# A change to a kernel

A Trainium2 kernel in raw Bass. Each change is traced through the code before it is run; then its result is given, and at the end why.

## The inputs

From the reference program:

~~~python
kernel_name = 'mk_xattn_ffn_d2_seqx_r8_b5e570'
~~~

The reference program's inputs, by name, type and shape:

~~~text
x: float32 [8, 256, 128]
ctx_768: float32 [8, 256, 96]
mask_BxS2_bk0: bool [8, 256]
L0_xattn_ln_x_g: float32 [96]
L0_xattn_ln_x_b: float32 [96]
L0_xattn_ln_l_g: float32 [128]
L0_xattn_ln_l_b: float32 [128]
L0_xattn_qn_g: float32 [64]
L0_xattn_kn_g: float32 [64]
L0_xattn_Wq: float32 [128, 128]
L0_xattn_Wkv: float32 [256, 96]
L0_xattn_Wlkv: float32 [256, 128]
L0_xattn_Wo: float32 [128, 128]
L0_xattn_bo: float32 [128]
L0_ffn_wqkv: float32 [2, 128, 1536]
L0_ffn_q_scale: float32 [2, 64]
L0_ffn_k_scale: float32 [2, 64]
L0_ffn_wo: float32 [2, 512, 128]
L0_ffn_ln_g: float32 [2, 128]
L0_ffn_ln_b: float32 [2, 128]
L0_ffn_w1: float32 [2, 128, 682]
L0_ffn_b1: float32 [2, 682]
L0_ffn_w2: float32 [2, 341, 128]
L0_ffn_b2: float32 [2, 128]
L1_xattn_Wq: float32 [128, 512]
L1_xattn_Wk: float32 [96, 512]
L1_xattn_Wv: float32 [96, 512]
L1_xattn_Wo: float32 [512, 128]
L1_xattn_bo: float32 [128]
L1_ffn_clip_x: float32 [1]
L1_ffn_clip_down: float32 [1]
L1_ffn_w_gate: float32 [352, 128]
L1_ffn_w_up: float32 [352, 128]
L1_ffn_w_down: float32 [128, 352]
~~~

## The kernel

This version passes the check below. Parts that the changes do not touch are left out, as marked.

~~~python
from contextlib import ExitStack
import numpy as np
import concourse.bass as bass
from concourse import mybir
from concourse.alu_op_type import AluOpType as ALU
ACT = mybir.ActivationFunctionType
AXX = mybir.AxisListType.X
F32 = mybir.dt.float32
BF16 = mybir.dt.bfloat16
U8 = mybir.dt.uint8
U32 = mybir.dt.uint32
P = 128
B, S, D, DC = 8, 256, 128, 96
T = B * S // P
DH = 64
HA = 2
H = 8
INNER = H * DH
WINDOW = 64
HID = int(D * 4 * 2 / 3)
# ... lines 21 to 26 stand in the diff
N_CONST = 10
A_LOADS = 13
QCH = [(0, 128), (128, 128), (256, IQ - 256)]
# ... lines 30 to 37 stand in the diff
TAIL = {k: [n for s in v for n in s if n[0].isupper()] for k, v in PIECES.items()}
PER_BATCH = {k: len(FRONT[k]) + len(TAIL[k]) for k in PIECES}
assert all(len(FRONT[k]) % 2 == 0 and len(TAIL[k]) % 2 == 0 for k in PIECES)
UNIT_BASE = {"A": 0, "B": B * UNITS["A"], "C": B * UNITS["A"] + DEPTH * B * UNITS["B"]}
PIECE_BASE = {"A": 0, "B": B * PER_BATCH["A"], "C": B * (PER_BATCH["A"] + DEPTH * PER_BATCH["B"])}
def unit_base(ph, layer):
    return UNIT_BASE[ph] + layer * (B * UNITS["B"]) if ph == "B" else UNIT_BASE[ph]
def piece_turn(ph, layer, where, b, name):
    half = PIECE_BASE[ph] // 2
    if ph == "B":
        half = layer * (B * PER_BATCH["B"] // 2) + half
    nf, n = len(FRONT[ph]), PER_BATCH[ph]
    if where == "front":
        at, names = 0, FRONT[ph]
    elif where == "first":
        at, names = nf, FRONT[ph]
    elif where == "tail":
        at, names = B * n - len(TAIL[ph]), TAIL[ph]
    else:
        at = 2 * nf - n
        names = TAIL[ph] if where == "last" else [m for s in PIECES[ph] for m in s]
        half = b * (n // 2) + half
    k = names.index(name)
    return k % 2, half + (at + k - k % 2) // 2
def pieces_before(ph, layer, where, b):
    half = PIECE_BASE[ph] // 2
    if ph == "B":
        half = layer * (B * PER_BATCH["B"] // 2) + half
    if where == "first":
        return half + len(FRONT[ph]) // 2
    return b * (PER_BATCH[ph] // 2) + half + (2 * len(FRONT[ph]) - PER_BATCH[ph]) // 2
def pieces_of(ph, slot, where):
    return [n for n in PIECES[ph][slot]
            if (where != "first" or n[0].islower()) and (where != "last" or n[0].isupper())]
def unit(ph, s):
    if ph == "A":
# ... lines 74 to 81 left out
def over_batches(eng, body):
    body(0, 0, "first")
    with eng.Fori(0, (B - 2) // 2) as i:
        body(i * 2 + 1, 1, "mid")
        body(i * 2 + 2, 0, "mid")
# ... lines 87 to 90 left out
def program(nc, t_in, out):
    sems = {}
    def sem(name):
        if name not in sems:
            sems[name] = ctx.enter_context(nc.semaphore(name))
        return sems[name]
    def wait_apart(eng, *waits):
        for which, value in waits:
            eng.wait_ge(which, value)
        eng.sem_inc(sem("apart"), 1)
    with ExitStack() as ctx:
        def sb(name, shape, dt=F32):
            return ctx.enter_context(nc.sbuf_tensor(name, shape, dt))
        PS = ctx.enter_context(nc.psum_tensor("PS", [P, 8, 512], F32))
        SB, TB, OB, FB = 0, 2, 4, 6
        x = sb("x", [P, T, D])
        y = sb("y", [P, T, D])
        xy = sb("xy", [P, T, D])
        big = sb("big", [P, 3 * T * P])
        hq = big[:].rearrange("p (c t) -> p c t", c=3)
        lat = big[:, 0:T * D].rearrange("p (t d) -> p t d", t=T)
        qT = big[:, T * D:T * D + 8 * S].rearrange("p (a c s) -> p a c s", a=2, c=4)
        kT = big[:, T * D + 8 * S:T * D + 16 * S].rearrange("p (a c s) -> p a c s", a=2, c=4)
        hh2 = big[:, 0:3 * 512].rearrange("p (c t) -> p c t", c=3)
        ctxs = sb("ctxs", [P, T, DC])
        ctxT = sb("ctxT", [DC, B, S])
        mv = sb("mv", [P, T, 2])
        rstd = sb("rstd", [P, T])
        mvl = sb("mvl", [P, T, 2])
        rstdl = sb("rstdl", [P, T])
        mvc = sb("mvc", [P, T, 2])
        rstdc = sb("rstdc", [P, T])
        bst = sb("bst", [P, T, 6])
        bst2 = sb("bst2", [P, T, 6])
        ltmp = sb("ltmp", [P, T])
        neghalf = sb("neghalf", [P, T])
# ... lines 127 to 204 left out
        wsc = sb("wsc", [P, 8])
        winv = sb("winv", [P, 8])
        gus = sb("gus", [P, 8])
        diag = sb("diag", [P, P])
        dsc = sb("dsc", [P, D])
        qt = sb("qt", [P, 2, 512])
        zqb = sb("zqb", [P, 512], BF16)
        zqT = sb("zqT", [P, 512], BF16)
        hqb = sb("hqb", [P, 3, 512], BF16)
        am = sb("am", [P, T])
        am2 = sb("am2", [P, 12])
        sc = sb("sc", [P, 16])
        clips = sb("clips", [P, 2])
        yout = sb("yout", [P, 2, 4, D])
        qTf, kTf = qT.rearrange("p a c s -> p a (c s)"), kT.rearrange("p a c s -> p a (c s)")
        def psb(k):
            return PS[:, k, :].bitcast(BF16)
        full, free = [sem("piece_full0"), sem("piece_full1")], [sem("piece_free0"), sem("piece_free1")]
        def scores_at(ph, s, n=None):
            return PS[:, SB + s % 2, 0:n or 512]
        def probs(ph, s):
            if ph == "B" and s >= 2:
                return pz[:, s % 2, :, WINDOW:S], pz[:, s % 2].rearrange("p n k -> p (n k)")
            return pb[:, s % 2, :], pb[:, s % 2, :]
        block = ctx.enter_context(nc.Block())
        @block.sync
        def _(sp):
            def load(dst, src, name):
                sp.dma_start(dst, src).then_inc(sem(name), 16)
            def row(a):
# ... lines 235 to 242 stand in the diff
            load(wcA[:], t_in["WkvT"], "ld_A")
            load(woA[:], t_in["WoT"], "ld_A")
            load(boA[:], row(t_in["L0_xattn_bo"]).broadcast_to([P, D]), "ld_A")
            load(colA[:, 0:1], col(t_in["L0_xattn_ln_l_g"]), "ld_A")
            load(colA[:, 1:2], col(t_in["L0_xattn_ln_l_b"]), "ld_A")
            load(colA[0:DC, 2:3], col(t_in["L0_xattn_ln_x_g"]), "ld_A")
            load(colA[0:DC, 3:4], col(t_in["L0_xattn_ln_x_b"]), "ld_A")
# ... lines 250 to 255 stand in the diff
            load(shift_m[:], t_in["shift_m"], "ld_B0")
            load(carry_m[:], t_in["carry_m"], "ld_B0")
            def load_wo(dst, src, name):
                for m in range(2):
                    for r in range(2):
                        pair = src[(4 * m + 2 * r) * DH:(4 * m + 2 * r + 2) * DH]
                        load(dst[r * DH:(r + 1) * DH, 2 * m:2 * m + 2], pair.rearrange("(e d) n -> d e n", e=2), name)
            def later_loads():
                load(ctxT[:], t_in["ctxT"], "ld_C")
                load(wqC[:], t_in["L1_xattn_Wq"], "ld_C")
                load(wkC[:], t_in["L1_xattn_Wk"], "ld_C")
                load(wvC[:], t_in["L1_xattn_Wv"], "ld_C")
                load_wo(woC, t_in["L1_xattn_Wo"], "ld_C")
                load(boC[:], row(t_in["L1_xattn_bo"]).broadcast_to([P, D]), "ld_C")
                sp.wait_ge(sem("const"), N_CONST)
                for k, name in enumerate(("L1_ffn_w_gate", "L1_ffn_w_up")):
                    load(wgu[:, k, 0:2, :], t_in[name][0:256].rearrange("(c p) n -> p c n", p=P), "ld_D")
                    load(wgu[0:IQ - 256, k, 2, :], t_in[name][256:IQ], "ld_D")
                load(wdn[:], t_in["L1_ffn_w_down"], "ld_D")
                load(clips[:, 0:1], t_in["L1_ffn_clip_x"].rearrange("(o n) -> o n", o=1).broadcast_to([P, 1]), "ld_D")
                load(clips[:, 1:2], t_in["L1_ffn_clip_down"].rearrange("(o n) -> o n", o=1).broadcast_to([P, 1]), "ld_D")
            def attention_weights(layer):
                load(wqkv[:], t_in["L0_ffn_wqkv"][layer], "ld_wqkv")
                load_wo(woB, t_in["L0_ffn_wo"][layer], "ld_wqkv")
                load(qkg[:, 0, :], t_in["L0_ffn_q_scale"][layer:layer + 1, :].broadcast_to([P, DH]), "ld_wqkv")
                load(qkg[:, 1, :], t_in["L0_ffn_k_scale"][layer:layer + 1, :].broadcast_to([P, DH]), "ld_wqkv")
            def ffn_weights(layer):
                load(w1[:], t_in["L0_ffn_w1"][layer], "ld_w12")
                load(w2[:, 0:2, :], t_in["L0_ffn_w2"][layer, 0:256].rearrange("(c p) n -> p c n", p=P), "ld_w12")
                load(w2[0:HID - 256, 2, :], t_in["L0_ffn_w2"][layer, 256:HID], "ld_w12")
                for g in range(2):
                    for c, (c0, m) in enumerate(HCH):
# ... lines 288 to 299 left out
                attention_weights(layer)
                sp.wait_ge(sem("y_ready"), layer * B + B)
                ffn_weights(layer)
            with sp.Fori(0, 4) as g:
                sp.wait_ge(sem("y_out"), g + 1)
                sp.dma_start(out[bass.ds(g * 2, 2)].rearrange("b (j p) d -> p (b j) d", p=P),
                             x[:, bass.ds(g * 4, 4), :]).then_inc(sem("stored"), 16)
            sp.wait_ge(sem("stored"), 4 * 16)
        @block.gpsimd
        def _(pool):
            tt, ts = nc.gpsimd.tensor_tensor, nc.gpsimd.tensor_scalar
            for m in (ident, identb, ones, onesb, neghalf):
                nc.gpsimd.memset(m[:], 0.0 if m is ident or m is identb else -0.5 if m is neghalf else 1.0) \
                    .then_inc(sem("const0"), 1)
            pool.wait_ge(sem("const0"), 5)
            for m in (ident, identb):
                nc.gpsimd.affine_select(out=m[:], in_=m[:], compare_op=ALU.not_equal, fill=1.0, base=0,
                                        pattern=[[-1, P]], channel_multiplier=1).then_inc(sem("const"), 1)
            nc.gpsimd.memset(negr[:], -ROUND).then_inc(sem("const"), 1)
            nc.gpsimd.memset(wgu[:, :, 2, :], 1.0).then_inc(sem("const"), 1)
            nc.gpsimd.memset(am2[:], 0.0).then_inc(sem("const"), 1)
            for p in range(2):
                nc.gpsimd.memset(VA[:, p, :, :, DH:VW], 1.0).then_inc(sem("const"), 1)
            nc.gpsimd.memset(pz[:], 0.0).then_inc(sem("const"), 1)
            nc.gpsimd.memset(maskb[:], 0.0).then_inc(sem("const"), 1)
            nc.gpsimd.memset(hB[:], 0.0).then_inc(sem("const"), 1)
            def rsqrt(dst, src, tmp, lift, op, tmp_sem, nth, scale=None):
                if scale is None:
                    ts(tmp, src, lift, None, op).then_inc(sem(tmp_sem), 1)
                else:
                    ts(tmp, src, scale, lift, ALU.mult, op).then_inc(sem(tmp_sem), 1)
# ... lines 331 to 343 stand in the diff
                tt(zx[:], x[:, bass.ds(b * 2, 2), :], mvt[:, 0:2, 0:1].broadcast_to([P, 2, D]), ALU.subtract) \
                    .then_inc(sem(ph + "_xc"), 1)
                rsqrt(rt[:, 0:2], mvt[:, 0:2, 1], ltmp[:, 0:2], 1e-5, ALU.add, ph + "_xtmp", b + 1).then_inc(sem(ph + "_xr"), 1)
                wait_apart(pool,
                           (sem(ph + "_xr"), b + 1),
                           (sem(ph + "_xc"), b + 1))
                tt(y[:, bass.ds(b * 2, 2), :], zx[:], rt[:, 0:2].unsqueeze(2).broadcast_to([P, 2, D]), ALU.mult) \
                    .then_inc(sem("y_ready" if ph == "A" else "C_z"), 1)
            def a_norm(f, p, k):
                wait_apart(pool,
                           (sem("A_ss"), f * 3 + k + 1))
                rsqrt(rsA[:, k, :], ssA[:, k, :], rtmp[:, 0:4], 1e-16, ALU.max, "A_tmp", f * 3 + k + 1,
                      1.0 / DH).then_inc(sem("A_rs"), 1)
                wait_apart(pool,
                           (sem("A_rs"), f * 3 + k + 1),
                           (sem("A_raw"), f * 3 + k + 1))
                raw = qkr[:, k, D:2 * D] if k < 2 else kcr[:].rearrange("p j d -> p (j d)")
                r = rsA[:, k, 2:4] if k < 2 else rsA[:, k, :]
                n = raw.shape[1] // DH
                rawh = raw.rearrange("p (n d) -> p n d", n=n)
                if k < 2:
                    ts(rq[:, p, k, :], rsA[:, k, 0:2], DH ** -0.5, None, ALU.mult).then_inc(sem("A_rq"), 1)
                tt(rawh, rawh, r.unsqueeze(2).broadcast_to([P, n, DH]), ALU.mult).then_inc(sem("A_kn"), 1)
            def a_front(f, p, ks):
                for k in ks:
                    a_norm(f, p, k)
            def make_bands():
                pool.wait_ge(sem("ld_band"), 2 * 16)
                nc.gpsimd.tensor_copy(band_a[:], gel[:, 0, :]).then_inc(sem("bands"), 1)
                nc.gpsimd.tensor_copy(band_b[:], gel[:, 1, 0:384]).then_inc(sem("bands"), 1)
# ... lines 374 to 381 stand in the diff
            next_input("A", B - 1)
            with pool.Fori(0, DEPTH) as layer:
                def b_copy(f, where, b):
                    wait_apart(pool,
                               (sem("y_ready"), layer * B + f + 1))
                    nc.gpsimd.tensor_copy(hn[:], y[:, bass.ds(f * 2, 2), :]).then_inc(sem("B_yf"), 1)
                def b_norm(f, fp, m, where, b):
                    nth = layer * (4 * B) + f * 4 + m + 1
                    j, is_q = m // 2, m % 2
                    k, turn = piece_turn("B", layer, where, b, "%s%d" % ("kq"[is_q], j))
                    wait_apart(pool,
                               (free[k], turn + 1))
                    tt(rot[:, m, :], rot[:, m, :], rsin[:, is_q, :], ALU.add).then_inc(sem("B_sum"), 1)
                    wait_apart(pool,
                               (sem("B_ss"), nth))
                    dst = rsq[:, fp, j, :] if is_q else rs[:]
                    rsqrt(dst, ss[:, m, :], btmp[:, is_q, :], 1e-24, ALU.max, "B_tmp", nth).then_inc(sem("B_rs"), 1)
                    if not is_q:
                        wait_apart(pool,
                                   (sem("B_sum"), nth),
                                   (sem("B_rs"), nth))
                        r3 = rot[:, m, :].rearrange("p (h d) -> p h d", h=H)
                        tt(r3, r3, rs[:].unsqueeze(2).broadcast_to([P, H, DH]), ALU.mult).then_inc(sem("B_rot"), 1)
                def b_front(f, fp, where, b):
                    b_copy(f, where, b)
                    for m in range(4):
                        b_norm(f, fp, m, where, b)
                b_front(0, 0, "front", 0)
                def b_body(b, p, where):
                    if where != "last":
                        b_front(b + 1, 1 - p, where, b)
# ... lines 413 to 418 left out
                def f_rstd(g):
                    wait_apart(pool,
                               (sem("F_hst"), layer * 4 + g + 1))
                    rsqrt(rs[:, 0:4], mvh[:, :, 1], rtmp[:, 0:4], 1e-5, ALU.add, "F_tmp",
# ... lines 423 to 428 left out
            def c_rstd(f):
                wait_apart(pool,
                           (sem("C_yst"), f + 1))
                rsqrt(rstd[:, 0:2], mvl[:, 0:2, 1], rtmp[:, 0:2], 1e-5, ALU.add, "C_ytmp", f + 1).then_inc(sem("C_yr"), 1)
            def c_copy(f, where, b):
                wait_apart(pool,
                           (sem("ld_C"), 9 * 16))
                if where != "front":
                    pool.wait_ge(sem("s_ready"), b * UNITS["C"] + UNIT_BASE["C"] + 1)
# ... lines 438 to 440 left out
            def c_body(b, p, where):
# ... lines 442 to 444 left out
                if where != "first":
                    next_input("C", b - 1)
            over_batches(pool, c_body)
            next_input("C", B - 1)
# ... lines 449 to 454 left out
            for g in range(4):
                pool.wait_ge(sem("D_yo"), g + 1)
                xb = x[:, g * 4:g * 4 + 4, :]
                tt(xb, yout[:, g % 2], xb, ALU.add).then_inc(sem("y_out"), 1)
        @block.tensor
        def _(pe):
# ... lines 461 to 465 left out
            def scores(ph, u, s, b, p, layer, where):
                j, heads, k0, nk = unit(ph, s)
# ... lines 468 to 471 left out
                if ph == "A":
# ... lines 473 to 476 left out
                for n, h in enumerate(heads):
                    lo = h % 2 * DH
                    if ph == "A":
                        q, k = qTf[lo:lo + DH, p, j * P:(j + 1) * P], kTf[lo:lo + DH, p, 0:2 * S]
                    else:
                        q = qT[lo:lo + DH, p, h // 2, j * P:(j + 1) * P]
                        k = kT[lo:lo + DH, p, h // 2, k0:k0 + nk]
                    i = mm(bank[:, n * nk:(n + 1) * nk], q, k, start=(ph == "C"),
                           stop=(ph == "C" or n == len(heads) - 1))
                i.then_inc(sem("s_ready"), 1)
            def turn_probs(ph, u, s):
                if ph == "A":
# ... lines 489 to 491 left out
                src = probs(ph, s)[1]
                for k in range(4):
                    i = tr(PS[:, TB + s % 2, k * P:(k + 1) * P], src[:, k * P:(k + 1) * P], ident[:])
                i.then_inc(sem("t_ready"), 1)
            def sum_values(ph, u, s, p):
# ... lines 497 to 499 left out
                if ph == "A":
# ... lines 501 to 513 left out
            def make_piece(ph, layer, where, b, name, p=0):
# ... lines 515 to 523 left out
                elif name[0] == "W":
                    if ph == "A":
# ... lines 526 to 534 left out
                elif ph == "A":
# ... lines 536 to 541 left out
                    elif name[:3] == "lat":
# ... lines 543 to 557 left out
                elif ph == "B":
# ... lines 559 to 562 left out
                    elif name[:-1] in ("q", "k", "v"):
                        read("t0")
                        read("t1")
# ... lines 566 to 575 left out
                else:
# ... lines 577 to 580 left out
                    elif name[0] == "q":
                        read("t0")
                        read("t1")
                        for n, c in enumerate((0, 1) if name == "q01" else (2, 3)):
                            i = mm(ps[:, n * S:(n + 1) * S], wqC[:, c * P:(c + 1) * P], hT[:, 0:S], start=True, stop=True)
                    elif name[0] == "k":
                        for n, c in enumerate((0, 1) if name == "k01" else (2, 3)):
# ... lines 588 to 593 left out
            def attention(ph, layer):
                base, n = unit_base(ph, layer), UNITS[ph]
                if ph != "A":
# ... lines 597 to 600 left out
                def body(b, p, where):
                    for s in range(n):
                        u = b * n + s + base
                        s2, p2 = (s - 2, p) if s >= 2 else (n + s - 2, 1 - p)
                        lag = s >= 2 or where != "first"
# ... lines 606 to 608 left out
                        if lag and ph == "A":
# ... lines 610 to 612 left out
                        if lag and ph != "A":
# ... lines 614 to 624 left out
            attention("A", 0)
            pe.wait_ge(sem("ld_B0"), 3 * 16)
            pe.wait_ge(sem("bands"), 2)
            with pe.Fori(0, DEPTH) as layer:
# ... lines 629 to 632 left out
                    pe.wait_ge(sem(name), unit_base("B", layer) + B * UNITS["B"])
# ... lines 634 to 645 left out
                def f_up(g):
                    for c, (c0, m) in enumerate(HCH):
# ... lines 648 to 652 left out
                def f_down(g):
# ... lines 654 to 656 left out
                    for j in range(4):
                        for c, (c0, m) in enumerate(HCH):
# ... lines 659 to 676 left out
            attention("C", 0)
            for name in ("exp_done", "pT_ready", "o_done"):
                pe.wait_ge(sem(name), UNIT_BASE["C"] + B * UNITS["C"])
            for k in range(2):
                pe.wait_ge(free[k], (PIECE_BASE["C"] + B * PER_BATCH["C"]) // 2)
            pe.wait_ge(sem("D_wq"), 1)
            for k in range(2):
                for c, (c0, m) in enumerate(QCH):
                    tr(psb(k)[:, c0:c0 + m], wqb[0:m, k, c, :], identb[0:m, 0:m])
            for c, (c0, m) in enumerate(QCH):
# ... lines 687 to 693 left out
            def d_up(g):
                pe.wait_ge(sem("D_zT"), g + 1)
                for c, (c0, m) in enumerate(QCH):
# ... lines 697 to 707 left out
            def d_down(g, first=False):
                pe.wait_ge(sem("D_hq"), g + 1)
                if not first:
                    pe.wait_ge(sem("D_yo"), g)
                for j in range(4):
                    for c, (c0, m) in enumerate(QCH):
# ... lines 714 to 720 left out
        def _(act):
# ... lines 722 to 726 left out
            def exps(ph, u, s, b, p):
                j, heads, k0, nk = unit(ph, s)
                act.wait_ge(sem("nb_ready"), u + 1)
                bank, dst = PS[:, SB + s % 2, :], probs(ph, s)[0]
                if ph == "A":
                    i = af(dst, bank, ACT.Exp, bias=nb[:, s % 2, 0:1], scale=rq[:, p, j, s % 2:s % 2 + 1])
                else:
                    if ph == "B" and s < 2:
                        dst = dst.rearrange("p (n k) -> p n k", n=len(heads))
                    elif ph == "C":
                        dst = dst.rearrange("p (n k) -> p n k", n=2)
                    for n in range(len(heads)):
                        by = rsq[:, p, j, heads[n]:heads[n] + 1] if ph == "B" else DH ** -0.5
                        i = af(dst[:, n, :], bank[:, n * nk:(n + 1) * nk], ACT.Exp, bias=nb[:, s % 2, n:n + 1],
                               scale=by, accum_out=den[:, s % 2, n:n + 1])
                i.then_inc(sem("exp_done"), 1)
            def read_piece(ph, layer, where, b, name, p):
# ... lines 744 to 752 left out
                elif ph == "A" and name == "t":
# ... lines 754 to 756 left out
                elif ph == "A" and name == "qk":
                    af(qTf[:, fp, 0:S], ps[:, 0:S], ACT.Identity, scale=colA[:, 6:7])
                    af(kTf[:, fp, S:2 * S], ps[:, S:2 * S], ACT.Copy).then_inc(done, 1)
                elif ph == "A" and name == "kc":
                    af(kTf[:, fp, 0:S], ps[:, 0:S], ACT.Copy).then_inc(done, 1)
                elif ph == "A":
# ... lines 763 to 780 left out
                elif ph == "B" and name in ("q0", "q1", "k0", "k1"):
# ... lines 782 to 787 left out
                elif name[1] == "t":
                    dst = qT if name[0] == "q" else kT
                    af(dst[:, fp, :, j * P:(j + 1) * P], ps.rearrange("p (c n) -> p c n", c=4), ACT.Copy).then_inc(done, 1)
                else:
                    dst, c = qT if name[0] == "q" else kT, int(name[1])
                    af(dst[:, fp, c:c + 2, :], ps.rearrange("p (c n) -> p c n", c=2), ACT.Copy).then_inc(done, 1)
# ... lines 794 to 796 left out
            def attention(ph, layer):
# ... lines 798 to 800 left out
                def body(b, p, where):
                    for s in range(n):
                        u = b * n + s + base
                        if ph != "A" and (s >= 2 or where != "first"):
# ... lines 805 to 809 left out
                if ph != "A":
# ... lines 811 to 817 left out
            attention("A", 0)
            with act.Fori(0, DEPTH) as layer:
# ... lines 820 to 824 left out
                def f_gelu(g):
                    for c, (c0, m) in enumerate(HCH):
# ... lines 827 to 832 left out
                        f_copy(g + 1)
            attention("C", 0)
            act.wait_ge(sem("ld_D"), 7 * 16)
            af(sc[:, 2:4], clips[:], ACT.Exp, scale=-1.0).then_inc(sem("D_e"), 1)
            act.wait_ge(sem("D_scale"), 1)
            def d_copy(g):
                act.wait_ge(sem("D_T"), g + 1)
                af(zqT[:], psb(6)[:, 0:512], ACT.Copy).then_inc(sem("D_zT"), 1)
            d_copy(0)
            for g in range(4):
                for c, (c0, m) in enumerate(QCH):
                    act.wait_ge(sem("D_up"), g * 3 + c + 1)
                    if g >= 1:
                        act.wait_ge(sem("D_h"), g * 3 + c - 2)
                    af(gel[0:m, c, :], PS[0:m, c, :], ACT.Silu, scale=gus[0:m, c:c + 1]).then_inc(sem("D_gate"), 1)
                if g < 3:
                    d_copy(g + 1)
            def d_integers(g, first=False):
                act.wait_ge(sem("D_hr"), g + 1)
                if not first:
                    act.wait_ge(sem("D_down"), g)
                af(hqb[:], hh[:], ACT.Identity, bias=negr[:, 0:1]).then_inc(sem("D_hq"), 1)
            d_integers(0, True)
            with act.Fori(1, 4) as g:
                d_integers(g)
        @block.vector
        def _(dve):
            tt, ts, stt = nc.vector.tensor_tensor, nc.vector.tensor_scalar, nc.vector.scalar_tensor_tensor
            red = nc.vector.tensor_reduce
            def then(instruction, name, value, step=1):
                which = sem(name) if isinstance(name, str) else name
# ... lines 864 to 895 stand in the diff
            dve.wait_ge(sem("ln_rstd"), 3)
            def piece(ph, layer, where, b, name):
                k, turn = piece_turn(ph, layer, where, b, name)
                dve.wait_ge(full[k], turn + 1)
                return PS[:, FB + k, :], free[k], turn
            def maxima(ph, u, s, b, p):
                j, heads, k0, nk = unit(ph, s)
                nh = len(heads)
                dve.wait_ge(sem("s_ready"), u + 1)
                m = mx[:, s % 2, 0:nh]
                red(m, PS[:, SB + s % 2, 0:nh * nk].rearrange("p (n k) -> p n k", n=nh), AXX, ALU.max) \
                    .then_inc(sem("mx_ready"), 1)
                dve.wait_ge(sem("mx_ready"), u + 1)
                if ph == "A":
                    i = stt(nb[:, s % 2, 0:1], m, -1.0, rq[:, p, j, s % 2:s % 2 + 1], ALU.mult, ALU.mult)
                elif ph == "B":
                    r = rsq[:, p, j, heads[0]:heads[-1] + 1:2]
                    i = stt(nb[:, s % 2, 0:nh], m, -1.0, r, ALU.mult, ALU.mult)
                else:
                    i = ts(nb[:, s % 2, 0:nh], m, -(DH ** -0.5), None, ALU.mult)
                i.then_inc(sem("nb_ready"), 1)
            def scale_probs(ph, u, s):
                _, heads, _, nk = unit(ph, s)
                nh = len(heads)
                dve.wait_ge(sem("exp_done"), u + 1)
                r = rden[:, s % 2, 0:nh]
                nc.vector.reciprocal(r, den[:, s % 2, 0:nh]).then_inc(sem("rden"), 1)
                dve.wait_ge(sem("rden"), u + 1)
                e = probs(ph, s)[0]
                if ph == "C" or s < 2:
                    e = e.rearrange("p (n k) -> p n k", n=nh)
                if nh == 4:
                    i = tt(e, e, r.unsqueeze(2).broadcast_to([P, nh, nk]), ALU.mult)
                else:
                    for n in range(nh):
                        i = ts(e[:, n, :], e[:, n, :], rden[:, s % 2, n:n + 1], None, ALU.mult)
                i.then_inc(sem("p_scaled"), 1)
            def read_outputs(ph, u, s, p):
                j, heads, _, _ = unit(ph, s)
                dve.wait_ge(sem("o_ready"), u + 1)
                if ph == "A":
# ... lines 937 to 939 left out
                    i = ts(oA[:, p, j, heads[0] * DH:(heads[0] + 1) * DH], po[:, 0:DH], r, None, ALU.mult)
                else:
                    for n, c in enumerate(chunks_of(ph, s)):
# ... lines 943 to 948 left out
            def front_norm(ph, f):
                if ph == "C":
                    dve.wait_ge(sem("C_yst"), f + 1)
                    dve.wait_ge(sem("C_yr"), f + 1)
                for j in range(2):
                    if ph == "A":
                        ts(hn[:, j, :], lat[:, f * 2 + j, :], mvl[:, f * 2 + j, 0:1], rstdl[:, bass.ds(f * 2 + j, 1)],
                           ALU.subtract, ALU.mult)
                        i = ts(xn[:, j, :], ctxs[:, f * 2 + j, :], mvc[:, f * 2 + j, 0:1],
                               rstdc[:, bass.ds(f * 2 + j, 1)], ALU.subtract, ALU.mult)
                    else:
                        i = ts(hn[:, j, :], xy[:, f * 2 + j, :], mvl[:, j, 0:1], rstd[:, j:j + 1], ALU.subtract, ALU.mult)
                i.then_inc(sem(ph + "_hn"), 1)
            def c_sum(f):
                xb, yb, xyb = (a[:, bass.ds(f * 2, 2), :] for a in (x, y, xy))
                then(tt(xyb, xb, yb, ALU.add), "C_xy", f + 1)
                for j in range(2):
                    i = nc.vector.bn_stats(bst[:, j, :], xy[:, f * 2 + j, :])
                then(i, "C_ybn", f + 1)
                for j in range(2):
                    i = nc.vector.bn_aggr(mvl[:, j, :], bst[:, j, :])
                i.then_inc(sem("C_yst"), 1)
            def new_tokens(ph, nth, tiles):
                for j in range(2):
                    i = nc.vector.bn_stats(bstf[:, j, :], x[:, tiles + j, :])
                then(i, ph + "_bn", nth)
                if not isinstance(nth, int) or nth > 1:
                    wait_apart(dve,
                               (sem("y_ready" if ph == "A" else "C_z"), nth - 1))
                for j in range(2):
                    i = nc.vector.bn_aggr(mvt[:, j, :], bstf[:, j, :])
                i.then_inc(sem(ph + "_xst"), 1)
            def read_piece(ph, layer, where, b, name):
                f = 0 if where == "front" else b + 1
                bt = b - 1
                if ph == "A" and name in ("lat0", "lat1", "ctx"):
                    k = ("lat0", "lat1", "ctx").index(name)
                    dve.wait_ge(sem("A_sq"), f * 3 + k + 1)
                    red(ssA[:, k, :], sq[:, 0:4 * DH].rearrange("p (n d) -> p n d", n=4), AXX, ALU.add) \
                        .then_inc(sem("A_ss"), 1)
                elif ph == "A" and name == "W":
                    ps, done, turn = piece(ph, layer, where, b, name)
                    xb = x[:, bass.ds(bt * 2, 2), :]
                    then(tt(xb, ps[:, 0:S].rearrange("p (j d) -> p j d", j=2), xb, ALU.add), done, turn + 1)
                    then(tt(xb, xb, boA[:].unsqueeze(1).broadcast_to([P, 2, D]), ALU.add), "A_x", b)
                    new_tokens("A", b, bt * 2)
                elif ph == "B" and name in ("q0", "q1", "k0", "k1"):
# ... lines 996 to 1002 left out
                    tt(rot[:, m, :].rearrange("p (h d) -> p h d", h=H), ps.rearrange("p (h d) -> p h d", h=H),
                       c.unsqueeze(1).broadcast_to([P, H, DH]), ALU.mult)
                    if where != "front" or m >= 2:
                        dve.wait_ge(sem("B_sum"), nth - 2)
                    tt(rsin[:, m % 2, :].rearrange("p (h two d) -> p h two d", two=2, d=DH // 2), p4[:, :, ::-1, :],
                       sn.rearrange("p (two d) -> p two d", two=2).unsqueeze(1).broadcast_to([P, H, 2, DH // 2]),
                       ALU.mult).then_inc(done, 1)
                    red(ss[:, m, :], sq[:].rearrange("p (h d) -> p h d", h=H), AXX, ALU.add).then_inc(sem("B_ss"), 1)
                elif ph != "A" and name[0] == "W":
                    j = int(name[1])
                    ps, done, turn = piece(ph, layer, where, b, name)
                    if ph == "B":
                        tt(y[:, bt * 2 + j, :], ps[:, 0:D], y[:, bt * 2 + j, :], ALU.add).then_inc(done, 1)
                    else:
                        xt = x[:, bt * 2 + j, :]
                        then(tt(xt, ps[:, 0:D], xy[:, bt * 2 + j, :], ALU.add), done, turn + 1)
                        tt(xt, xt, boC[:], ALU.add).then_inc(sem("C_x"), 1)
                        if j == 1:
                            wait_apart(dve,
                                       (sem("C_x"), b * 2))
                            new_tokens("C", b, bt * 2)
            def magnitudes(t0, t1):
                dve.wait_ge(sem("C_z"), t1 // 2)
                red(am[:, t0:t1], y[:, t0:t1, :], AXX, ALU.max, apply_absolute_value=True).then_inc(sem("C_am"), 1)
            wg6, wq6 = wgu[:].rearrange("p k c d -> p (k c) d"), wqb[:].rearrange("p k c d -> p (k c) d")
            def quantise_weights(step):
                if step == 0:
                    dve.wait_ge(sem("ld_D"), 7 * 16)
                    red(wsc[:, 0:6], wg6, AXX, ALU.max, apply_absolute_value=True)
                    red(wsc[:, 6:7], wdn[:], AXX, ALU.max, apply_absolute_value=True).then_inc(sem("D_s"), 1)
                elif step == 1:
                    dve.wait_ge(sem("D_s"), 1)
                    then(ts(wsc[:, 0:7], wsc[:, 0:7], 1.0 / QMAX, None, ALU.mult), "D_s", 2)
                    nc.vector.reciprocal(winv[:, 0:7], wsc[:, 0:7]).then_inc(sem("D_s"), 1)
                elif step == 2:
                    dve.wait_ge(sem("D_s"), 3)
                    for n in range(6):
                        ts(wg6[:, n, :], wg6[:, n, :], winv[:, n:n + 1], QMAX, ALU.mult, ALU.min)
                    ts(wdn[:], wdn[:], winv[:, 6:7], QMAX, ALU.mult, ALU.min).then_inc(sem("D_s"), 1)
                elif step == 3:
                    dve.wait_ge(sem("D_s"), 4)
                    ts(wg6, wg6, -QMAX - 1.0, ROUND, ALU.max, ALU.add)
                    ts(wdn[:], wdn[:], -QMAX - 1.0, ROUND, ALU.max, ALU.add).then_inc(sem("D_s"), 1)
                elif step == 4:
                    dve.wait_ge(sem("D_s"), 5)
                    ts(wq6, wg6, ROUND, None, ALU.subtract)
                    ts(wdb[:], wdn[:], ROUND, None, ALU.subtract)
                    ts(diag[:], ident[:], wsc[:, 6:7], None, ALU.mult).then_inc(sem("D_wq"), 1)
            def attention(ph, layer):
                base, n = unit_base(ph, layer), UNITS[ph]
                if ph == "C":
                    c_sum(0)
                if ph != "B":
                    front_norm(ph, 0)
# ... lines 1057 to 1062 stand in the diff
                        u = b * n + s + base
                        if s == 0 and ph == "A" and where != "last":
                            front_norm(ph, b + 1)
                        if ph == "A":
                            if s >= 2 or where != "first":
                                copy_probs(u - 2, (s - 2) % n)
                        elif s >= 1 or where != "first":
                            scale_probs(ph, u - 1, (s - 1) % n)
                        maxima(ph, u, s, b, p)
                        if s == 0 and ph == "C" and where != "last":
                            c_sum(b + 1)
                        if s == 1 and ph == "C" and where != "last":
                            front_norm(ph, b + 1)
                        if s >= 3 or where != "first":
# ... lines 1077 to 1082 stand in the diff
                                magnitudes((s - 5) * 4, (s - 4) * 4)
                over_batches(dve, body)
                last = base + B * n
                if ph == "A":
                    copy_probs(last - 2, n - 2)
                else:
                    scale_probs(ph, last - 1, n - 1)
                read_outputs(ph, last - 3, n - 3, 1)
                if ph == "A":
                    copy_probs(last - 1, n - 1)
                read_outputs(ph, last - 2, n - 2, 1)
                read_outputs(ph, last - 1, n - 1, 1)
                for name in TAIL[ph]:
                    read_piece(ph, layer, "tail", B, name)
                if ph == "C":
                    magnitudes(T - 4, T)
            attention("A", 0)
            dve.wait_ge(sem("ld_B0"), 3 * 16)
            with dve.Fori(0, DEPTH) as layer:
                dve.wait_ge(sem("ld_wqkv"), layer * 112 + 112)
                for w in range(2):
                    g1 = qkg[:, w, :].unsqueeze(1).broadcast_to([P, 2, DH])
                    tt(xeff[:, :, 2 * w, :], xpos[:, :, 2 * w, :], g1, ALU.mult)
                    halves = qkg[:, w, :].rearrange("p (two d) -> p two d", two=2)[:, ::-1, :]
                    for j in range(2):
                        i = tt(xeff[:, j, 2 * w + 1, :].rearrange("p (two d) -> p two d", two=2),
                               xpos[:, j, 2 * w + 1, :].rearrange("p (two d) -> p two d", two=2), halves, ALU.mult)
                then(i, "xeff", layer + 1)
                attention("B", layer)
                dve.wait_ge(sem("ld_w12"), layer * (12 * 16) + 12 * 16)
                def f_front(g):
# ... lines 1114 to 1119 left out
                    for j in range(4):
                        i = nc.vector.bn_stats(bstf[:, j, :], hs[:, j, :])
                    then(i, "F_bn", nth)
                    for j in range(4):
                        i = nc.vector.bn_aggr(mvh[:, j, :], bstf[:, j, :])
                    i.then_inc(sem("F_hst"), 1)
                def f_apply(g):
# ... lines 1127 to 1129 left out
                    for j in range(4):
                        i = ts(hs[:, j, :], hs[:, j, :], mvh[:, j, 0:1], rs[:, j:j + 1], ALU.subtract, ALU.mult)
                    i.then_inc(sem("F_hn"), 1)
                def f_gate(g, c):
                    c0, m = HCH[c]
                    dve.wait_ge(sem("F_gel"), layer * 12 + g * 3 + c + 1)
                    stt(hhs[g % 2][0:m, c, :], PS[0:m, c, :], b1[0:m, 0, c:c + 1], gel[0:m, c, :], ALU.add, ALU.mult) \
                        .then_inc(sem("F_hh"), 1)
                def f_residual(g):
# ... lines 1139 to 1142 left out
                    then(tt(yb, PS[:, 7, :].rearrange("p (j d) -> p j d", j=4), yb, ALU.add), "F_y0", nth)
                    tt(yb, yb, b2[:].unsqueeze(1).broadcast_to([P, 4, D]), ALU.add).then_inc(sem("y_ready"), 2)
# ... lines 1145 to 1159 left out
            attention("C", 0)
            def scale_of(c, k, nth):
                dve.wait_ge(sem("D_all"), k + 1)
                dve.wait_ge(sem("D_e"), 1)
                then(ts(sc[:, c + 4:c + 5], sc[:, 2 + k:3 + k], 1.0, None, ALU.add), "D_s", nth)
                then(nc.vector.reciprocal(sc[:, c + 5:c + 6], sc[:, c + 4:c + 5]), "D_s", nth + 1)
                then(stt(sc[:, c + 6:c + 7], sc[:, c + 1:c + 2], 1.0 / QMAX, sc[:, c + 5:c + 6], ALU.mult, ALU.mult),
                     "D_s", nth + 2)
                then(nc.vector.reciprocal(sc[:, c + 7:c + 8], sc[:, c + 6:c + 7]), "D_s", nth + 3)
# ... lines 1169 to 1177 left out
            ts(gus[:, 0:6], wsc[:, 0:6], sc[:, 6:7], None, ALU.mult).then_inc(sem("D_scale"), 1)
            dve.wait_ge(sem("D_scale"), 1)
            def d_quant(g):
                zt = y[:, g * 4:g * 4 + 4, :]
                q3 = qt[:].rearrange("p k (j d) -> p k j d", j=4)
                then(ts(q3[:, 0], zt, sc[:, 7:8], QMAX, ALU.mult, ALU.min), "D_q0", g + 1)
                then(ts(qt[:, 1, :], qt[:, 0, :], -QMAX - 1.0, ROUND, ALU.max, ALU.add), "D_q1", g + 1)
                if g >= 1:
                    dve.wait_ge(sem("D_T"), g)
                ts(zqb[:], qt[:, 1, :], ROUND, None, ALU.subtract).then_inc(sem("D_zq"), 1)
            def d_gate(g):
# ... lines 1189 to 1193 left out
                for c, (c0, m) in enumerate(QCH):
                    dve.wait_ge(sem("D_gate"), g * 3 + c + 1)
                    stt(hq[0:m, c, g * 512:(g + 1) * 512], PS[0:m, 3 + c, :], gus[0:m, 3 + c:4 + c], gel[0:m, c, :],
                        ALU.mult, ALU.mult).then_inc(sem("D_h"), 1)
# ... lines 1198 to 1209 left out
            then(ts(dsc[:], dsc[:], sc[:, 14:15], None, ALU.mult), "D_s", 14)
            def d_round(g):
                if g >= 1:
                    dve.wait_ge(sem("D_hq"), g)
                then(ts(hh[:], hq[:, :, g * 512:(g + 1) * 512], sc[:, 15:16], QMAX, ALU.mult, ALU.min), "D_h1", g + 1)
                ts(hh[:], hh[:], -QMAX - 1.0, ROUND, ALU.max, ALU.add).then_inc(sem("D_hr"), 1)
            def d_out(g):
# ... lines 1217 to 1219 left out
                tt(yout[:, g % 2], PS[:, 7, :].rearrange("p (j d) -> p j d", j=4),
                   dsc[:].unsqueeze(1).broadcast_to([P, 4, D]), ALU.mult).then_inc(sem("D_yo"), 1)
# ... lines 1222 to 1249 left out
def kernel(**inputs):
# ... lines 1251 to 1256 left out
    arrays["WqT"], arrays["WkvT"] = a["L0_xattn_Wq"].T, a["L0_xattn_Wkv"].T
    arrays["WlkvT"], arrays["WoT"] = a["L0_xattn_Wlkv"].T, a["L0_xattn_Wo"].T
    arrays["ctxT"] = a["ctx_768"].transpose(2, 0, 1)
# ... lines 1260 to 1262 left out
    t_in = {k: nc.dram_tensor("in_" + k, v.shape, mybir.dt.from_np(v.dtype), kind="ExternalInput").ap()
            for k, v in arrays.items()}
# ... lines 1265 to 1268 left out
~~~

## The check

Each version is built for the chip and then run in the instruction-level simulator with its race detector on. The run must end, and the outputs must be finite and agree with the reference within bounds. A version can fail by a data race, a semaphore race, a deadlock, NaN or inf, wrong values, a read of memory that it has not written, or a refusal by the build. The simulator fills memory that was never written with NaN and refuses most reads of bytes that still belong to an earlier tile.

## Change 1, to the kernel above

~~~diff
--- before.py
+++ after.py
@@ -21,6 +21,7 @@
 DEPTH = 2
 IQ = 352
 QMAX = 127.0
+LN_PARTS = [(0, 4), (4, T)]
 BIG = 1e28
 ROUND = 1.5 * 2.0 ** 23
 HCH = [(0, 128), (128, 128), (256, HID - 256)]
@@ -30,8 +31,8 @@
 VW = DH + 1
 PIECES = {
     "A": [["t"], ["lat0", "lat1"], ["ctx", "O"], ["W", "qk", "kc"]],
-    "B": [["t0", "t1"], ["k0", "q0"], ["k1", "v0"], ["q1", "W0"], ["v1", "W1", "kt0", "qt0"], ["qt1", "kt1"]],
-    "C": [["k01"], ["t0", "t1"], ["q01"], ["q23", "W0"], ["k23"], ["W1"], ["v0"], ["v1"]],
+    "B": [["t0", "t1"], ["k0", "q0"], ["k1", "v0"], ["q1", "W0"], ["v1", "kt0", "W1", "qt0"], ["kt1", "qt1"]],
+    "C": [["k01"], ["t0", "t1"], ["q01"], ["W0"], ["q23"], ["k23", "W1"], ["v0"], ["v1"]],
 }
 UNITS = {k: len(v) for k, v in PIECES.items()}
 FRONT = {k: [n for s in v for n in s if n[0].islower()] for k, v in PIECES.items()}
@@ -235,8 +236,11 @@
                 return a.rearrange("(o n) -> o n", o=1)
             def col(a):
                 return a.rearrange("(n o) -> n o", o=1)
-            load(x[:], t_in["x"].rearrange("b (j p) d -> p (b j) d", p=P), "ld_x")
-            load(ctxs[:], t_in["ctx_768"].rearrange("b (j p) d -> p (b j) d", p=P), "ld_ctx")
+            def load_tokens(part):
+                lo, hi = LN_PARTS[part]
+                for dst, name in ((x, "x"), (ctxs, "ctx_768")):
+                    load(dst[:, lo:hi], t_in[name][lo // 2:hi // 2].rearrange("b (j p) d -> p (b j) d", p=P), "ld_tokens")
+            load_tokens(0)
             load(mask8[:], t_in["mask"], "ld_mask")
             load(wqlA[:, 0:D], t_in["WqT"], "ld_A")
             load(wqlA[:, D:3 * D], t_in["WlkvT"], "ld_A")
@@ -250,6 +254,7 @@
             for h in range(HA):
                 load(colA[h * DH:(h + 1) * DH, 4:5], col(t_in["L0_xattn_qn_g"]), "ld_A")
                 load(colA[h * DH:(h + 1) * DH, 5:6], col(t_in["L0_xattn_kn_g"]), "ld_A")
+            load_tokens(1)
             load(gel[:, 0, :], t_in["band_a"], "ld_band")
             load(gel[:, 1, 0:384], t_in["band_b"], "ld_band")
             load(xpos[:], t_in["xpos"].rearrange("(j p) k d -> p j k d", p=P), "ld_B0")
@@ -331,13 +336,17 @@
                 wait_apart(pool,
                            (sem(tmp_sem), nth))
                 return tt(dst, tmp, neghalf[:, 0:tmp.shape[1]], ALU.pow)
-            pool.wait_ge(sem("ln_stats"), 1)
-            rsqrt(rstd[:], mv[:, :, 1], ltmp[:], 1e-5, ALU.add, "ln_tmp", 1).then_inc(sem("ln_rstd"), 1)
-            pool.wait_ge(sem("ln_rstd"), 1)
-            rsqrt(rstdc[:], mvc[:, :, 1], ltmp[:], 1e-5, ALU.add, "ln_tmp", 2).then_inc(sem("ln_rstd"), 1)
-            pool.wait_ge(sem("ln_rstd"), 2)
-            pool.wait_ge(sem("ln_stats"), 2)
-            rsqrt(rstdl[:], mvl[:, :, 1], ltmp[:], 1e-5, ALU.add, "ln_tmp", 3).then_inc(sem("ln_rstd"), 1)
+            def ln_rstd(part, stage):
+                lo, hi = LN_PARTS[part]
+                n = part * 3 + stage * 2
+                pool.wait_ge(sem("ln_stats"), part * 2 + stage + 1)
+                for k, (dst, src) in enumerate(([(rstd, mv), (rstdc, mvc)], [(rstdl, mvl)])[stage]):
+                    if n + k:
+                        pool.wait_ge(sem("ln_rstd"), n + k)
+                    rsqrt(dst[:, lo:hi], src[:, lo:hi, 1], ltmp[:, 0:hi - lo], 1e-5, ALU.add, "ln_tmp", n + k + 1) \
+                        .then_inc(sem("ln_rstd"), 1)
+            ln_rstd(0, 0)
+            ln_rstd(0, 1)
             def next_input(ph, b):
                 wait_apart(pool,
                            (sem(ph + "_xst"), b + 1))
@@ -374,8 +383,13 @@
             a_front(0, 0, (0, 1, 2))
             make_bands()
             def a_body(b, p, where):
+                if where == "first":
+                    ln_rstd(1, 0)
                 if where != "last":
                     a_front(b + 1, 1 - p, (0, 1, 2))
+                if where == "first":
+                    ln_rstd(1, 1)
+                    pool.wait_ge(sem("ln_rstd"), 6)
                 if where != "first":
                     next_input("A", b - 1)
             over_batches(pool, a_body)
@@ -864,32 +878,36 @@
                 instruction.then_inc(which, step)
                 wait_apart(dve,
                            (which, value))
+            def ln_stats(part):
+                lo, hi = LN_PARTS[part]
+                dve.wait_ge(sem("ld_tokens"), (part + 1) * 2 * 16)
+                for t in range(lo, hi):
+                    nc.vector.bn_stats(bst[:, t, :], x[:, t, :])
+                    i = nc.vector.bn_stats(bst2[:, t, :], ctxs[:, t, :])
+                then(i, "ln_bn", part * 3 + 1)
+                for t in range(lo, hi):
+                    nc.vector.bn_aggr(mv[:, t, :], bst[:, t, :])
+                    i = nc.vector.bn_aggr(mvc[:, t, :], bst2[:, t, :])
+                i.then_inc(sem("ln_stats"), 1)
+            def ln_latents(part):
+                lo, hi = LN_PARTS[part]
+                dve.wait_ge(sem("ln_stats"), part * 2 + 1)
+                dve.wait_ge(sem("ln_rstd"), part * 3 + 1)
+                for t in range(lo, hi):
+                    i = ts(lat[:, t, :], x[:, t, :], mv[:, t, 0:1], rstd[:, t:t + 1], ALU.subtract, ALU.mult)
+                then(i, "ln_bn", part * 3 + 2)
+                for t in range(lo, hi):
+                    i = nc.vector.bn_stats(bst[:, t, :], lat[:, t, :])
+                then(i, "ln_bn", part * 3 + 3)
+                for t in range(lo, hi):
+                    i = nc.vector.bn_aggr(mvl[:, t, :], bst[:, t, :])
+                i.then_inc(sem("ln_stats"), 1)
+            ln_stats(0)
             dve.wait_ge(sem("ld_mask"), 16)
             dve.wait_ge(sem("const"), N_CONST)
             ts(maskb[0:1, :, 0:S], mask8[0:1, :].bitcast(U8).rearrange("p (b k) -> p b k", b=B), BIG, -BIG, ALU.mult, ALU.add) \
                 .then_inc(sem("masked"), 1)
-            dve.wait_ge(sem("ld_x"), 16)
-            for t in range(T):
-                i = nc.vector.bn_stats(bst[:, t, :], x[:, t, :])
-            dve.wait_ge(sem("ld_ctx"), 16)
-            for t in range(T):
-                i = nc.vector.bn_stats(bst2[:, t, :], ctxs[:, t, :])
-            then(i, "ln_bn", 1)
-            for t in range(T):
-                nc.vector.bn_aggr(mv[:, t, :], bst[:, t, :])
-                i = nc.vector.bn_aggr(mvc[:, t, :], bst2[:, t, :])
-            i.then_inc(sem("ln_stats"), 1)
-            dve.wait_ge(sem("ln_stats"), 1)
-            dve.wait_ge(sem("ln_rstd"), 1)
-            for t in range(T):
-                i = ts(lat[:, t, :], x[:, t, :], mv[:, t, 0:1], rstd[:, t:t + 1], ALU.subtract, ALU.mult)
-            then(i, "ln_bn", 2)
-            for t in range(T):
-                i = nc.vector.bn_stats(bst[:, t, :], lat[:, t, :])
-            then(i, "ln_bn", 3)
-            for t in range(T):
-                i = nc.vector.bn_aggr(mvl[:, t, :], bst[:, t, :])
-            i.then_inc(sem("ln_stats"), 1)
+            ln_latents(0)
             dve.wait_ge(sem("ld_A"), A_LOADS * 16)
             tt(colA[:, 6:7], colA[:, 4:5], colA[:, 5:6], ALU.mult).then_inc(sem("gains"), 1)
             dve.wait_ge(sem("ln_stats"), 2)
@@ -1057,6 +1075,9 @@
                 for name in FRONT[ph]:
                     read_piece(ph, layer, "front", 0, name)
                 def body(b, p, where):
+                    if ph == "A" and where == "mid" and p:
+                        dve.wait_ge(sem("ln_stats"), 4)
+                        dve.wait_ge(sem("ln_rstd"), 6)
                     if ph == "B":
                         dve.wait_ge(sem("B_rs"), layer * (4 * B) + b * 4 + 4)
                     for s in range(n):
@@ -1077,6 +1098,10 @@
                             read_outputs(ph, u - 3, (s - 3) % n, p if s >= 3 else 1 - p)
                         for name in pieces_of(ph, s, where):
                             read_piece(ph, layer, where, b, name)
+                        if ph == "A" and where == "first" and s == 0:
+                            ln_stats(1)
+                        if ph == "A" and where == "first" and s == 2:
+                            ln_latents(1)
                         if ph == "C" and where == "last":
                             quantise_weights(s)
                             if s >= 5:
~~~

### Trace

1. Hunks in order.
- `LN_PARTS = [(0, 4), (4, T)]` is new, with T = 16.
- `PIECES`: B slots 4 and 5 are reordered. C moves `q23` to slot 4 and `k23` to slot 5. This touches the turns of banks FB and FB+1.
- Sync engine: the loads on `ld_x` and `ld_ctx` become `load_tokens(part)`, two loads each on one semaphore `ld_tokens`. Part 0 comes first and part 1 follows the colA loads.
- Pool: `ln_rstd(part, stage)` replaces three rsqrt calls, touching `ltmp`, `ln_tmp`, `ln_rstd`, `ln_stats`. Part 1 moves into `a_body` at "first".
- Vector: `ln_stats`, `ln_latents`; part 0 before the attention, part 1 in slots 0 and 2 of batch 0. Waits are added at "mid" with p = 1.

2. PIECES, B. The front list has 12 names (t0 t1 k0 q0 k1 v0 q1 v1 kt0 qt0 kt1 qt1) and TAIL is W0 W1; both are even, so the assert holds. For "first", `at` = 12. For "mid", `at` = 2*12 - 14 = 10, so b = 1 starts at 14 + 10 = 24 = 12 + 12. Turns stay contiguous. The bank is `k % 2` of the index in the list, and `piece_turn` is the one source for b_norm and for `piece`. kt0 comes after k0 and k1, as before, and qt after q0 and q1. The PE and ACT bodies of kt/qt are left out; nothing printed depends on qt1 preceding kt1.

3. PIECES, C. There are still 8 slots. W0 stays in slot 3, W1 in slot 5. The previous batch's last unit is read in slot 2 by `read_outputs(ph, u - 3, (s - 3) % n, ...)`, before W0. k23 shares slot 5 with W1, ahead of the next batch's scores. The front still orders k01, t0, t1, q01, q23, k23, and the total is 10, even. No fault is visible.

4. Token loads. `load` does `.then_inc(sem(name), 16)`. The sync engine issues x[0:4] and ctxs[0:4], then mask and the 13 ld_A loads, then x[4:16] and ctxs[4:16]. The lines from `load_tokens(0)` to `load_tokens(1)` are all printed: mask, wqlA twice, wcA, woA, boA, colA. None is an `sp.wait_ge`. All four token DMAs can therefore be in flight together, and together raise `ld_tokens` to 64. Shapes fit: part 0 takes batches 0 to 1 (4 tiles), part 1 batches 2 to 7 (12 tiles).

5. The waiter: `dve.wait_ge(sem("ld_tokens"), (part + 1) * 2 * 16)`, which is 32 for part 0. Which increments can meet it? The intended ones are 16 from x[0:4] and 16 from ctxs[0:4]. But if ctxs[0:4] is late, 16 from x[0:4] plus 16 from x[4:16] also gives 32. Could issue order on the sync queue rule that out? The Trainium skill's DMA page says completion is not FIFO per issuing engine, since each SDMA engine finishes on its own. It warns specifically that two DMAs in flight on one semaphore let an earlier threshold pass before the earlier data landed, and prescribes one semaphore per in-flight slot. On HWDGE a transfer with k < 16 even posts 16 - k at once. So 32 does not identify part 0's two DMAs.

6. Does another wait close it? Vector's `ln_stats(0)` comes first in its stream, directly after the helper definitions; the `ld_mask` wait and the `const` wait now stand after it and cover other data anyway. `bn_stats(bst[:, t, :], x[:, t, :])` thus reads x[0:4] and ctxs[0:4] on the strength of 32 alone. The printed neighbours differ: ld_A is waited for at its total, 13 * 16; ld_B0 at 3 * 16; ld_wqkv at 112 per layer, with the sync engine waiting on `free[0]` and `free[1]` between groups. Nothing does the like here. The wait at 32 is one that different increments can meet. Part 1's wait at 64 is the full total and is sound.

7. Pool ltmp chain. Part 0: stage 0 has n = 0, waits ln_stats 1, writes rstd (nth 1), waits ln_rstd 1, writes rstdc (nth 2). Stage 1 has n = 2, waits ln_stats 2 and ln_rstd 2, nth 3. Part 1: n = 3, ln_stats 3, nth 4 and 5; then n = 5, ln_stats 4, nth 6. Each reuse of `ltmp` waits for the previous pow. `pool.wait_ge(sem("ln_rstd"), 6)` precedes the first next_input, which also uses ltmp. The chain is whole.

8. Vector ln_bn values: 1, 2, 3 for part 0 and 4, 5, 6 for part 1, in stream order. `ln_latents(1)` waits ln_stats 3 and ln_rstd 4, the latter being rstd[4:16]. The slices of bst, mv and mvl are disjoint from part 0's. `lat` uses big columns 0 to 2047, and qT begins at T*D = 2048, so no overlap appears.

9. Deadlock? Pool in "first" waits ln_stats 3; vector gives it after slot 0, whose front_norm(1) reads tiles 2 and 3, both in part 0. Slot 1's lat0 and lat1 give A_ss without needing pool's part 1. Slot 2 reads ctx, then ln_latents(1) waits ln_rstd 4, which pool raised before a_front(1). Pool finishes a_front(1), whose last A_ss comes in slot 2 ahead of ln_latents, then waits ln_stats 4, which ln_latents raises. No cycle is found.

10. First use of part 1: b = 1 is "mid" with p = 1, and calls front_norm(2), tiles 4 and 5. The added waits for ln_stats 4 and ln_rstd 6 stand ahead of it, and later batches follow in the same stream. For x, new_tokens and the W add write tiles 0 and 1 only from b = 1 on, after ln_latents(1) has read tiles 4 to 15 on the same engine.

11. Weighing. The reordering, the pool chain and the split statistics hold on the printed lines. The fault is the shared `ld_tokens`: the wait at 32 is ambiguous on every build, since four unordered DMAs of 16 increment it. A stale or NaN read, or a data race on x[0:4] or ctxs[0:4], would be only its consequence on some timings. The forecast is a semaphore race reported at the first vector wait.

Verdict before the run: it fails with a semaphore race (chance of passing: 8 in 100).

### Result

The version failed with a semaphore race.

~~~text
SemaphoreRace: SP (I-68) increments semaphore 104:ld_tokens from 32 to 48 and is not ordered after DVE (I-4493)'s wait for it >= 32, which can be met by SP (I-52) (incremented it to 16), SP (I-53) (incremented it to 32) and also by SP (I-53) (incremented it to 32) and this update: on hardware the wait may pass after either.
~~~

## Trying a fix

Step 5 already found this fault. DVE (I-4493) is the wait of `ln_stats(0)` for `ld_tokens` >= 32; SP (I-52) and SP (I-53) are part 0's two loads, and SP (I-68), from `load_tokens(1)`, can stand in for one of them. Each part needs its own semaphore, waited at its full 32.

~~~diff
--- before.py
+++ after.py
@@ -240,5 +240,6 @@
                 lo, hi = LN_PARTS[part]
                 for dst, name in ((x, "x"), (ctxs, "ctx_768")):
-                    load(dst[:, lo:hi], t_in[name][lo // 2:hi // 2].rearrange("b (j p) d -> p (b j) d", p=P), "ld_tokens")
+                    load(dst[:, lo:hi], t_in[name][lo // 2:hi // 2].rearrange("b (j p) d -> p (b j) d", p=P),
+                         "ld_tokens%d" % part)
             load_tokens(0)
             load(mask8[:], t_in["mask"], "ld_mask")
@@ -881,5 +882,5 @@
             def ln_stats(part):
                 lo, hi = LN_PARTS[part]
-                dve.wait_ge(sem("ld_tokens"), (part + 1) * 2 * 16)
+                dve.wait_ge(sem("ld_tokens%d" % part), 2 * 16)
                 for t in range(lo, hi):
                     nc.vector.bn_stats(bst[:, t, :], x[:, t, :])
~~~

Only x[0:4] and ctxs[0:4] raise `ld_tokens0`, so its 32 means both have landed; `ld_tokens1` works alike for part 1. Both waits are now at the full total, and no later load can meet them. Two semaphores replace the former `ld_x` and `ld_ctx`, so the count does not grow over the passing kernel. The remaining risk is a fault hidden behind this one, in the reordered pieces of B and C, whose PE and ACT bodies are partly left out. Chance of passing: 86 in 100.

The patched version passed the check.

The run confirms that with `ld_tokens0` and `ld_tokens1` each wait of `ln_stats` accepts only its own two loads, at their full 32; the patched version was not run on a chip. The patch cures the fault, adds no order between the loads and gives up no part of the change. The reordered `PIECES` passed too, though no run tested them alone. The printed lines show no other place to mend.

## Why change 1 failed

A wait for a count below a semaphore's total names no particular DMAs while others on it, ordered neither after those DMAs nor after the wait, are in flight. The rule comes from the message and from the Trainium skill's DMA page. Before the change `ld_x` and `ld_ctx` took one load each, and each wait stood at the full 16. A chip could be harmed too: `bn_stats` may read tiles of `x` or `ctxs` that have not landed, a hazard which that page reports as observed on trn2.

The trace in hindsight. The forecast was right. Steps 4 and 5 decided it, and step 6 found no other wait that closes the gap. Two steps hold a slip that does not touch the verdict. Step 10 says that `new_tokens` writes tiles of `x`; it only reads them with `bn_stats`, and the `tt` lines of piece W do the writing. Step 2 says that the ACT body of kt/qt is left out; it is printed, under `elif name[1] == "t":`. The recounts hold: a first wait at 32 against a total of 64, B piece position 24 (turn 12) for b = 1, C total 10 pieces, `ln_rstd` ending at 6, `lat` below column 2048.

The patched version passes with the reordered `PIECES`, the split pool chain and the added waits unchanged, which bears out the verdicts of steps 2, 3, 7, 8, 9 and 10 for the simulator only. Steps 2 and 3 rested partly on left-out tensor and scalar engine lines for the pieces.

To carry over. When one load is split into parts that are waited for separately, check whether the parts share a semaphore and a later part, not ordered after the earlier part's DMAs, can be in flight before the wait for an earlier one has passed: a threshold below the total then does not say which DMAs landed.
